# A change to a kernel

A Trainium2 kernel in raw Bass. Each change is traced through the code before it is run; then its result is given, and at the end why.

## The inputs

From the reference program:

~~~python
kernel_name = 'mk_gnn_preln_d4_gnn_r16_60fa2c'
~~~

The reference program's inputs, by name, type and shape:

~~~text
x: float32 [6250, 16]
src: int32 [206250]
dst: int32 [206250]
edge_attr_16: float32 [206250, 16]
edge_attr_8: float32 [206250, 8]
edge_type_90: int32 [206250]
L0_gnn_W1: float32 [16, 32]
L0_gnn_b1: float32 [32]
L0_gnn_W2: float32 [32, 16]
L0_gnn_b2: float32 [16]
L1_gnn_W_msg: float32 [16, 256]
L1_gnn_b_msg: float32 [256]
L1_gnn_W_attn: float32 [16, 256]
L1_gnn_b_attn: float32 [256]
L2_gnn_Ws: float32 [16, 16]
L2_gnn_Wa: float32 [1, 48]
L2_gnn_weight: float32 [30, 16, 16]
L2_gnn_w_comp: float32 [90, 30]
L3_gnn_root_w: float32 [16, 16]
L3_gnn_root_b: float32 [16]
L3_gnn_edge_w: float32 [8, 256]
L3_gnn_edge_b: float32 [256]
~~~

## The kernel

This version passes the check below. Parts that the changes do not touch are left out, as marked.

~~~python
import concourse.bass as bass
from concourse import mybir
from contextlib import ExitStack
N, E, F = 6250, 206250, 16
P = 125
C = E // P
J = N // P
R = 90
NB = 30
D8 = 8
BL = 50
NBL = C // BL
HALF = (NBL - 1) // 2
B1 = 10
NB1 = C // B1
THIRD = NB1 // 3
GROUPS = (2, 2, 2)
NG3 = len(GROUPS)
AT = sum(GROUPS)
NA = B1 - AT
SUB = 33
SUBW = C // SUB
MAXES = 2 * B1 - 1
CH = F * F
ROW = 3 * CH
AR = 35200
KX = 6 * F + 3
TW = F + 1
K9 = D8 + 1
PW = F * K9
BIG = 1e38
FAR = 1.0e6
EPS = 1e-5
NARROW = ("conv1", "conv2", "rel", "nn")
WIDTH = {"conv1": F, "conv2": F, "rel": 2 * F, "nn": F}
GROW = {"conv1": F, "conv2": F, "rel": TW, "nn": PW}
PICKED = NARROW
ROOTS = ("deg", "ln1", "ln2", "ln3", "ln4")
PARTS = 3
LANES = 8
NG = (J + LANES - 1) // LANES
Q4 = 4
CHUNKS = {"conv1": (3, 3), "conv2": (4, 3), "rel": (3, 3), "nn": (3, 3)}
NQ = {L: sum(c) for L, c in CHUNKS.items()}
XP = {L: Q4 * n for L, n in NQ.items()}
NP = {L: BL - n for L, n in XP.items()}
TRI = 3
NTRI = XP["nn"] // TRI
NPAIR = XP["rel"] // 2
HC = XP["rel"] // 2
PUTS = {"conv1": 1, "conv2": 1, "rel": 2, "nn": 0}
QW = Q4 * P
def graph_layers(nc, A, out):
    f32, i32, bf16, fp16 = mybir.dt.float32, mybir.dt.int32, mybir.dt.bfloat16, mybir.dt.float16
    ALU, ACT, AX = mybir.AluOpType, mybir.ActivationFunctionType, mybir.AxisListType
    X = AX.X
    ctx = ExitStack()
    with ctx:
        def sb(name, shape, dt=f32):
            return ctx.enter_context(nc.sbuf_tensor(name, shape, dt))
        def dram(name, shape, dt=f32):
            return nc.dram_tensor(name, shape, dt).ap()
        sems = {}
        def S(name):
            if name not in sems:
                sems[name] = ctx.enter_context(nc.semaphore(name))
            return sems[name]
        def pooled(L):
            return NP[L]
        def total(L, key):
            nq = NQ[L]
            codes = 48 if L == "rel" else 32
            return {"g0": 16 * pooled(L) * (HALF + 1), "g1": 16 * pooled(L) * HALF,
                    "r0": 16 * (HALF + 1), "r1": 16 * HALF, "run": NBL, "hg": 16, "hs": 16,
                    "ns": 16 * J, "merged": 1, "tt": 1, "cs": 1, "cb": 1,
                    "code0": codes * (HALF + 1), "code1": codes * HALF, "tb": 1,
                    "oh": 2 * NBL, "acc": nq * NBL, "mk": nq * NBL,
                    "sum": nq * NBL, "put": PUTS[L] * NBL}[key]
        def upto(L, key, value):
            return value + sum(total(M, key) for M in NARROW[:NARROW.index(L)])
# ... lines 81 to 114 left out
        gdst = sb("gdst", [P, F])
        srci = sb("srci", [P, C], i32)
        irel = sb("irel", [P, C], i32)
        TB = sb("TB", [P, PARTS, J * F], bf16)
        lane = sb("lane", [128, NG + 1])
        lanei = sb("lanei", [128, 2], i32)
        fold = sb("fold", [128, TW])
# ... lines 122 to 127 left out
        arena = sb("arena", [128, AR])
        def ar(a, n):
            return arena[0:P, a:a + n]
        SR = ar(22400, 2 * BL * 2 * F)
        EA = ar(25600, 2 * BL * F)
        def one_hots(L, ats):
            return [ar(at, NG * q * QW // 2).bitcast(bf16).rearrange("p (g c) -> p g c", g=NG)
                    for at, q in zip(ats, CHUNKS[L])]
        def codes(L, ats):
            return [arena[:, at:at + XP[L] * P // 2].bitcast(fp16) for at in ats]
        def masks(at):
            return arena[:, at:at + 3 * QW].rearrange("p (s c) -> p s c", s=3)
        GC = ar(0, 2 * BL * F).rearrange("p (s t w) -> p s t w", s=2, t=BL)
        GR = ar(0, 2 * NP["rel"] * TW).rearrange("p (s t w) -> p s t w", s=2, t=NP["rel"])
        HW = ar(900, BL * TW).rearrange("p (t w) -> p t w", t=BL)
        HS = ar(1760, 2 * XP["rel"] * TW).rearrange("p (s t w) -> p s t w", s=2, t=XP["rel"])
        TR2 = ar(4940, HC * CH)
        OT = [arena[0:R, at:at + HC * P // 2].bitcast(bf16) for at in (8012, 8762)]
        TI = [arena[:, at:at + XP["rel"] * P // 2].bitcast(fp16) for at in (30100, 31600)]
        GN = ar(0, 2 * NP["nn"] * PW).rearrange("p (s t w) -> p s t w", s=2, t=NP["nn"])
        GB = {"conv1": GC, "conv2": GC, "rel": GR, "nn": GN}
# ... lines 149 to 152 left out
        V = ar(2580, BL * TW)
        MR = V[:, 0:BL * F].rearrange("p (t c) -> p t c", t=BL)
        SC2 = V[:, BL * F:BL * TW]
        TM = ar(8988, XP["nn"] * PW)
        MN = ar(12444, BL * F).rearrange("p (t c) -> p t c", t=BL)
        E9 = ar(13244, 2 * BL * K9).rearrange("p (s t k) -> p s t k", s=2, k=K9)
        OH = {"conv1": one_hots("conv1", (7250, 16000)), "conv2": one_hots("conv2", (7250, 16000)),
              "rel": one_hots("rel", (9520, 14770)), "nn": one_hots("nn", (14144, 27200))}
        PI = {"conv1": codes("conv1", (27200, 28950)), "conv2": codes("conv2", (27200, 28950)),
              "rel": codes("rel", (20020, 25600)), "nn": codes("nn", (19394, 20894))}
        LI = {"conv1": codes("conv1", (30700, 32450)), "conv2": codes("conv2", (30700, 32450)),
              "rel": codes("rel", (27100, 28600)), "nn": codes("nn", (24000, 32450))}
        MK = {"conv1": masks(1600), "conv2": masks(1600), "rel": masks(3440), "nn": masks(7488)}
        o = 0
        XS = ar(o, 3 * B1 * ROW).rearrange("p (s a t c) -> p s a t c", s=3, a=3, t=B1); o += 3 * B1 * ROW
        GH = ar(o, 3 * B1 * F).rearrange("p (s t f) -> p s t f", s=3, t=B1); o += 3 * B1 * F
        XT = arena[0:KX, o:o + 3 * B1 * P // 2].bitcast(bf16).rearrange("p (s c) -> p s c", s=3); o += 3 * B1 * P // 2
        W6 = arena[0:KX, o:o + CH].bitcast(bf16); o += CH
        KR = ar(o, 3 * 2 * B1).rearrange("p (s t k) -> p s t k", s=3, k=2); o += 6 * B1
        neg = ar(o, P); o += P
        DC = ar(o, CH); o += CH
        SC = ar(o, 2 * CH).rearrange("p (a c) -> p a c", a=2); o += 2 * CH
        PB_END = o + 3 * NA * 2 * CH
        PB = ar(o, 3 * NA * 2 * CH).rearrange("p (s t a c) -> p s t a c", s=3, t=NA, a=2)
        CT = arena[:, o:o + 6 * P].rearrange("p (a c) -> p a c", a=6); o += 6 * P
        YT = arena[:, o:o + 6 * 126].rearrange("p (a c) -> p a c", a=6); o += 6 * 126
        FT = arena[:, o:o + 4 * P].rearrange("p (a c) -> p a c", a=4); o += 4 * P
        CB = ar(o, ROW); o += ROW
        HG = ar(o, ROW); o += ROW
        HM = ar(o, 3 * CH).rearrange("p (a c) -> p a c", a=3); o += 3 * CH
# ... lines 183 to 187 left out
        NODE = ar(0, 2 * 5 * ROW).rearrange("p (s j c) -> p s j c", s=2, j=5)
# ... lines 189 to 202 left out
        CQ = 15
# ... lines 204 to 206 left out
        TR = arena[0:P, 0:4 * R * TW].rearrange("p (s c) -> p s c", s=4)
        TP = arena[0:P, 0:J * (PW + F)].rearrange("p (j c) -> p j c", j=J)
        HT32 = arena[0:2 * F, 0:J * P]
        XN = ar(8000, J * 48).bitcast(bf16).rearrange("p (j k) -> p j k", k=6 * F)
        NT6 = arena[0:6 * F, 10500:10500 + J * P // 2].bitcast(bf16)
        WR6 = arena[0:6 * F, 13700:13700 + R * TW // 2].bitcast(bf16)
        WRB = arena[0:F, 14500:14500 + 3 * R * TW // 2].bitcast(bf16).rearrange("p (a c) -> p a c", a=3)
        NS = ar(20000, J * 2 * F)
        nodeT = arena[0:F, 22000:22000 + J * P]
        PS = ctx.enter_context(nc.psum_tensor("PS", [128, 4096], f32))
# ... lines 217 to 233 left out
        def nodes(t):
            return t.rearrange("(p j) f -> p (j f)", p=P)
        def edges(t):
            return t.rearrange("(p c) -> p c", p=P)
        def edges_w(t):
            return t.rearrange("(p c) f -> p (c f)", p=P)
        def flat(t):
            return t.rearrange("p j f -> p (j f)")
        ea16 = edges_w(A["edge_attr_16"])
        ea8 = edges_w(A["edge_attr_8"])
        def blocks(step, half, fori):
            step(0, 0, 0, True)
            step(1, 1, 0, True)
            with fori(1, half) as k:
                step(2 * k, 0, k, False)
                step(2 * k + 1, 1, k, False)
            step(2 * half, 0, half, False)
        def lagged(step, half, fori):
            step(0, 0, 0, True, None)
            step(1, 1, 0, True, (0, 0, 0, True))
            step(2, 0, 1, False, (1, 1, 0, True))
            with fori(1, half - 1) as k:
                step(2 * k + 1, 1, k, False, (2 * k, 0, k, False))
                step(2 * k + 2, 0, k + 1, False, (2 * k + 1, 1, k, False))
            step(2 * half - 1, 1, half - 1, False, (2 * half - 2, 0, half - 1, False))
            step(2 * half, 0, half, False, (2 * half - 1, 1, half - 1, False))
        def wide_dma(eng, to, of, sem):
            for a, b in ((0, 112), (112, P)):
                eng.dma_start(to[a:b], of[a:b]).then_inc(S(sem), 16)
        def triples(step, fori):
            for s in range(3):
                step(s, s, 0, True)
            with fori(1, THIRD) as k:
                for s in range(3):
                    step(3 * k + s, s, k, False)
        block = ctx.enter_context(nc.Block())
        @block.sync
        def _(sp):
# ... lines 272 to 316 left out
            sp.dma_start(w3[:, 0:PW].rearrange("i (o k) -> i o k", k=K9)[:, :, D8:K9],
                         A["L3_gnn_edge_b"].rearrange("(o i) -> i o", i=F).unsqueeze(2), allow_slow_non_contiguous=True).then_inc(S("l_w3"), 16)
            sp.dma_start(w3[:, PW:PW + F], A["L3_gnn_root_w"]).then_inc(S("l_w3"), 16)
            sp.wait_ge(S("l_w3"), 16 * 10)
            for a in range(LANES):
                sp.dma_start(foldw[a * F:(a + 1) * F, :], w3[:, 0:PW]).then_inc(S("l_w3"), 16)
            def narrow(L):
                def step(b, s, k, first):
                    if L == "rel" and not first:
                        sp.wait_ge(S("n_ot"), 2 * (b - 1))
                    elif not first:
                        sp.wait_ge(S("n_mk"), upto(L, "mk", NQ[L] * (b - 1)))
                    at, n = b * (BL * P) + NP[L] * P, XP[L] * P
                    if L == "rel":
# ... lines 331 to 347 left out
            sp.wait_ge(S("h_conv2"), 1)
            sp.dma_start(nodes(d_tab["conv2"]), flat(h)).then_inc(S("tab_conv2"), 16)
            narrow("conv2")
            sp.wait_ge(S("h_soft"), 1)
# ... lines 352 to 356 left out
            for n, part in enumerate((0, 1, 2, 0, 1, 0)):
                sp.dma_start(W6[n * F:(n + 1) * F, :], W1B[0:F, part, :]).then_inc(S("l_w6"), 16)
            for part in range(3):
                sp.dma_start(W6[6 * F + part:6 * F + part + 1, :], W1B[F:F + 1, part, :]).then_inc(S("l_w6"), 16)
            sp.wait_ge(S("wrel"), 1)
            sp.dma_start(d_w.rearrange("a r o -> r a o"), small[0:R, 640:896].rearrange("r (a o) -> r a o", a=F))\
# ... lines 363 to 372 left out
            def features(b, s):
                sp.dma_start(XT[:, s, :], d_x6[:, bass.ds(b * (B1 * P), B1 * P)]).then_inc(S(f"soft_x{s}"), 16)
            def flags(b, s):
                sp.dma_start(KR[:, s], edges_w(d_kr)[:, bass.ds(b * (2 * B1), 2 * B1)].rearrange("p (t k) -> p t k", k=2))\
                    .then_inc(S(f"soft_k{s}"), 16)
            def put(b, s, a, t, n):
                wide_dma(sp, edges_w(d_soft[a])[:, bass.ds(b * (B1 * CH) + t * CH, n * CH)],
                         XS[:, s, a, t:t + n, :].rearrange("p t c -> p (t c)"), f"soft_s{s}")
            def store(b, s, done):
                sp.wait_ge(S("soft_sum"), (B1 - 1) * b + B1 // 2)
                put(b, s, 1, 0, B1 // 2)
                put(b, s, 2, 0, B1 // 2)
                put(b, s, 0, 0, B1)
                sp.wait_ge(S("soft_done"), done)
                put(b, s, 1, B1 // 2, B1 // 2)
                put(b, s, 2, B1 // 2, B1 // 2)
            def soft(b, s, k, first, last=False):
                if not last:
                    if not first or s >= 1:
                        sp.wait_ge(S("soft_mm"), NG3 * b)
                    features(b + 2, (s + 2) % 3)
                if not first:
                    sp.wait_ge(S("soft_done"), b - 2)
                flags(b, s)
                if not first or s == 2:
                    store(b - 2, (s + 1) % 3, b - 1)
# ... lines 399 to 410 left out
            for n, part in enumerate((0, 1, 2, 0, 1, 0)):
                sp.dma_start(WR6[n * F:(n + 1) * F, :], WRB[:, part, :]).then_inc(S("l_w6"), 16)
            for j in range(J):
                sp.wait_ge(S("rel_act"), 2 * (j + 1))
# ... lines 415 to 420 left out
            sp.wait_ge(S("nn_rows"), 1)
            sp.dma_start(d_nn.rearrange("(p j) c -> p j c", p=P), TP[:, :, 0:PW]).then_inc(S("tab_nn"), 16)
            sp.wait_ge(S("tab_nn"), 16)
            narrow("nn")
# ... lines 425 to 428 left out
        def _(gp):
# ... lines 430 to 438 left out
            def gather(dst, table, index, sem):
                gp.indirect_dma_start(out=dst, out_offset=None, in_=table,
                                      in_offset=bass.IndirectOffsetOnAxis(ap=index, axis=0)).then_inc(S(sem), 16)
            def scatter(table, index, src, sem):
                gp.indirect_dma_start(out=table, out_offset=bass.IndirectOffsetOnAxis(ap=index, axis=0), in_=src,
                                      in_offset=None, bounds_check=table.shape[0] - 1, oob_is_err=False).then_inc(S(sem), 16)
            gp.wait_ge(S("q1"), 1)
            gp.wait_ge(S("d_sub"), 16)
# ... lines 447 to 509 left out
        def _(act):
            def store_runs(L):
                w = WIDTH[L]
                run = edges_w(d_run[L])
                return lambda b, s: act.dma_start(run[:, bass.ds(b * (BL * w), BL * w)],
                                                  SR[:, s * BL * w:(s + 1) * BL * w]).then_inc(S(f"n_r{s}"), 16)
            act.wait_ge(S("l_dst"), 32)
            act.dma_start(first_dst[:, :], edges(A["dst"])[:, 0:1], allow_slow_non_contiguous=True).then_inc(S("l_fd"), 16)
            def root(name):
                act.wait_ge(S("root_var"), ROOTS.index(name) + 1)
                act.activation(st2[:, :], st1[:, :], ACT.Sqrt).then_inc(S("root_std"), 1)
# ... lines 521 to 528 left out
            def put(L, b, s):
                act.wait_ge(S("n_sum"), upto(L, "sum", NQ[L] * (b + 1)))
                act.activation(GC[:, s, NP[L]:BL, :], PS[0:P, 3584:3584 + XP[L] * F].rearrange("p (t f) -> p t f", f=F),
                               ACT.Copy).then_inc(S("n_put"), 1)
            def pooled_rows(b, s, k, first):
                act.wait_ge(S(f"n_g{s}"), upto("rel", f"g{s}", 16 * NP["rel"] * (k + 1)))
                if not (first and s == 0):
                    act.wait_ge(S("n_run"), upto("rel", "run", b))
                act.activation(HW[:, 0:NP["rel"], :], GR[:, s], ACT.Copy).then_inc(S("n_gc"), 1)
            def put_half(b, s, first, c):
                act.wait_ge(S("n_sum"), upto("rel", "sum", NQ["rel"] * b + CHUNKS["rel"][0] * (c + 1)))
                if not first:
                    act.wait_ge(S("n_run"), upto("rel", "run", b - 1))
                act.activation(HS[:, s, c * HC:(c + 1) * HC, :],
                               PS[0:P, 3584 + c * HC * TW:3584 + (c + 1) * HC * TW].rearrange("p (t f) -> p t f", f=TW),
                               ACT.Copy).then_inc(S("n_put"), 1)
            def edge_rows(b, s, k, first):
                act.wait_ge(S(f"ea_{s}"), 16 * (HALF + 1 - s) + 16 * (k + 1))
                if not first:
                    act.wait_ge(S("n_run"), upto("nn", "run", b - 1))
                act.activation(E9[:, s, :, 0:D8], EA[:, s * BL * D8:(s + 1) * BL * D8].rearrange("p (t k) -> p t k", k=D8),
                               ACT.Copy).then_inc(S("n_e9"), 1)
            def x6_out(b, s, k, first, g):
                i = 5 * s + g
                act.wait_ge(S("x6_tr"), 5 * b + g + 1)
                if not first or i >= 2:
                    act.wait_ge(S(f"x6_{i % 2}"), 80 * k + 16 * (i // 2))
                bank = PS[0:KX, (i % 2) * 1024:(i % 2) * 1024 + B1 * 64].bitcast(bf16)\
                    .rearrange("p (t c) -> p t c", t=B1)
                act.activation(X6T[:, i % 2, :].rearrange("p (t c) -> p t c", t=B1), bank[:, :, 0:P],
                               ACT.Copy).then_inc(S("x6_ev"), 1)
                act.wait_ge(S("x6_ev"), 5 * b + g + 1)
                act.dma_start(d_x6[:, bass.ds(b * (BL * P) + g * (B1 * P), B1 * P)], X6T[:, i % 2, :])\
                    .then_inc(S(f"x6_{i % 2}"), 16)
            def picked(L):
# ... lines 564 to 585 left out
                if L == "nn":
                    act.wait_ge(S("n_tb"), upto(L, "tb", 1))
                lagged(step, HALF, act.Fori)
                if L == "rel":
# ... lines 590 to 602 left out
            for n in range((J + 3) // 4):
                act.wait_ge(S("t1"), n + 1)
                w = min(4, J - 4 * n) * P
                act.activation(nodeT[:, n * 500:n * 500 + w], PS[0:F, (n % 2) * 512:(n % 2) * 512 + w],
# ... lines 607 to 615 left out
            def scaled(b, s, k, t):
                n = t - AT
                act.wait_ge(S("soft_am"), NA * b + n + 1)
                if n == 0:
                    act.wait_ge(S(f"soft_g{s}"), 16 * B1 * (k + 1))
                    if not isinstance(b, int) or b >= 3:
                        act.wait_ge(S("soft_num"), 5 * (b - 2))
                bank = PS[0:P, (4 + n % 2) * 512:(5 + n % 2) * 512].rearrange("p (a i o) -> p i a o", a=2, i=F)
                for i in range(F):
                    ins = act.activation(PB[:, s, n].rearrange("p a (i o) -> p i a o", i=F)[:, i], bank[:, i], ACT.Copy,
                                         scale=GH[:, s, t, i:i + 1])
                ins.then_inc(S("soft_ap"), 1)
# ... lines 628 to 658 left out
            for n in range((J + 7) // 8):
                act.wait_ge(S("t2"), n + 1)
                w = min(8, J - 8 * n)
                bank = PS[0:6 * F, (n % 2) * 512:(n % 2 + 1) * 512].bitcast(bf16).rearrange("p (j c) -> p j c", j=8)
# ... lines 663 to 686 left out
            act.wait_ge(S("nn_ev"), (J + 2) // 3)
            act.activation(tmp2[:, :, :], TP[:, :, PW:PW + F], ACT.Copy).then_inc(S("nn_rows"), 1)
            picked("nn")
        @block.tensor
        def _(pe):
# ... lines 692 to 719 left out
            def carries(L, slot):
                w = WIDTH[L]
                pe.wait_ge(S("n_run"), upto(L, "run", NBL))
                tail = SR[:, slot * BL * w:(slot + 1) * BL * w].rearrange("p (t f) -> p t f", f=w)[:, BL - 1, :]
                pe.transpose(PS[0:w, 3072:3072 + P], tail, ident[0:P, 0:P]).then_inc(S("n_tt"), 1)
                pe.wait_ge(S("n_cs"), upto(L, "cs", 1))
                pe.transpose(PS[0:P, 3584:3584 + w], carryT[0:w, 0:P], ident[0:w, 0:w]).then_inc(S("n_cb"), 1)
            def node_transposes(sem, ready):
                pe.wait_ge(S(ready), 1)
                for n in range((J + 3) // 4):
                    if n >= 2:
                        pe.wait_ge(S(sem + "_ev"), n - 1)
                    for j in range(4 * n, min(4 * n + 4, J)):
                        ins = pe.transpose(PS[0:F, (n % 2) * 512 + (j % 4) * P:(n % 2) * 512 + (j % 4 + 1) * P],
                                           h[:, j, :], ident[0:P, 0:P])
                    ins.then_inc(S(sem), 1)
            def split_tr(b, s, k, first, g):
                i = 5 * s + g
                if g == 0:
                    pe.wait_ge(S("split"), b + 1)
                if not first or i >= 2:
                    pe.wait_ge(S("x6_ev"), 5 * b + g - 1)
                bank = PS[0:KX, (i % 2) * 1024:(i % 2) * 1024 + B1 * 64].bitcast(bf16)\
                    .rearrange("p (t c) -> p t c", t=B1)
                for t in range(B1):
                    ins = pe.transpose(bank[:, t, 0:P], X6[:, g * B1 + t, 0:KX], identb[0:P, 0:P])
                ins.then_inc(S("x6_tr"), 1)
            def pick(L, b, q, start):
# ... lines 748 to 753 left out
                    pe.wait_ge(S("n_mk"), upto(L, "mk", nq * b + q - 2))
                elif not start:
                    pe.wait_ge(S("n_mk"), upto(L, "mk", nq * (b - 1) + nq - 2 + (q - nq) % 3))
                for n, g in enumerate((0, NG - 1, *range(1, NG - 1))):
                    w = min(LANES, J - g * LANES) * F
                    for part in range(PARTS):
                        ins = pe.matmul(PS[0:w, 2048 + (q % 3) * 512:2048 + (q % 3) * 512 + QW],
                                        TB[:, part, g * LANES * F:g * LANES * F + w], OH[L][i][:, g, at:at + QW],
                                        start=n == 0 and part == 0, stop=n == NG - 1 and part == PARTS - 1)
                ins.then_inc(S("n_acc"), 1)
            def sum_lanes(L, b, q, start):
                if L == "rel" and (q == CHUNKS[L][0] or q == 0 and not start):
                    pe.wait_ge(S("n_put"), upto(L, "put", 2 * b + q // CHUNKS[L][0]))
                elif L != "nn" and q == 0 and not start:
                    pe.wait_ge(S("n_put"), upto(L, "put", b))
                pe.wait_ge(S("n_mk"), upto(L, "mk", NQ[L] * b + q + 1))
                for t in range(q * Q4, q * Q4 + Q4):
                    lanes = MK[L][:, q % 3, t % Q4 * P:(t % Q4 + 1) * P]
                    if L == "nn":
                        u = t // TRI
                        if t % TRI == 0 and (u >= 4 or not start):
                            pe.wait_ge(S("n_pr"), NPAIR * NBL + NTRI * b + u - 3)
                        at = (u % 4) * 512 + (t % TRI) * PW
                        ins = pe.matmul(PS[0:P, at:at + PW], lanes, foldw[:, :], start=True, stop=True)
                    else:
                        w = GROW[L]
                        ins = pe.matmul(PS[0:P, 3584 + t * w:3584 + (t + 1) * w], lanes, fold[:, 0:w], start=True, stop=True)
                ins.then_inc(S("n_sum"), 1)
            def type_weights(b, j, start):
# ... lines 783 to 785 left out
                for u in (2 * j, 2 * j + 1):
                    if u >= 4 or not start:
                        pe.wait_ge(S("n_pr"), NPAIR * b + u - 3)
                    for t in (2 * u, 2 * u + 1):
                        at = (u % 4) * 512 + t % 2 * CH
# ... lines 791 to 794 left out
            def picked(L):
                pe.wait_ge(S("n_tb"), upto(L, "tb", 1))
                nq = NQ[L]
                def step(b, s, k, first, last):
# ... lines 799 to 838 left out
            def products(b, s, k, g):
                if g == 0:
                    pe.wait_ge(S(f"soft_x{s}"), 16 * (k + 1))
                    if not isinstance(b, int) or b > 0:
                        pe.wait_ge(S("soft_prod"), NG3 * b)
                if g == 2:
                    pe.wait_ge(S("soft_prod"), NG3 * b + 1)
                for n in range(GROUPS[g]):
                    bank, t = 2 * (g % 2) + n, 2 * g + n
                    ins = pe.matmul(PS[0:P, bank * 512:(bank + 1) * 512], XT[:, s, t * P:(t + 1) * P],
                                    W6[:, :], start=True, stop=True)
                ins.then_inc(S("soft_mm"), 1)
            def scalable(b, s, k, t):
                n = t - AT
                if n == 0:
                    pe.wait_ge(S(f"soft_x{s}"), 16 * (k + 1))
                if not isinstance(b, int) or NA * b + n >= 2:
                    pe.wait_ge(S("soft_ap"), NA * b + n - 1)
                pe.matmul(PS[0:P, (4 + n % 2) * 512:(5 + n % 2) * 512], XT[:, s, t * P:(t + 1) * P],
                          W6[:, :], start=True, stop=True).then_inc(S("soft_am"), 1)
            def soft(b, s, k, first, left):
# ... lines 860 to 865 left out
                for n in range(6):
                    if n == 4 and left >= 2:
                        scalable(b + 2, (s + 2) % 3, k + (s >= 1), AT)
                    if n == 4 and left >= 1:
                        products(b + 1, ahead, k1, 2)
                    pe.wait_ge(S("soft_max"), MAXES * b + min(B1 + 1 + 2 * n, MAXES))
                    if not first or 6 * s + n >= 2:
                        pe.wait_ge(S("soft_exp"), 6 * b + n - 1)
# ... lines 874 to 908 left out
            for n in range((J + 7) // 8):
# ... lines 910 to 912 left out
                for j in range(8 * n, min(8 * n + 8, J)):
                    ins = pe.transpose(bank[:, j % 8, 0:P], XN[:, j, :], identb[0:P, 0:P])
                ins.then_inc(S("t2"), 1)
            pe.wait_ge(S("l_w6"), 16 * 15)
            pe.wait_ge(S("t2_ev"), (J + 7) // 8)
# ... lines 918 to 945 left out
        def _(dve):
            v = nc.vector
            count = [0]
            def link(ins):
                count[0] += 1
                ins.then_inc(S("dve"), 1)
                dve.wait_ge(S("dve"), count[0])
            def bc(ap, n):
                return ap.unsqueeze(2).broadcast_to([ap.shape[0], ap.shape[1], n])
            def mid(ap, n):
                return ap.unsqueeze(1).broadcast_to([ap.shape[0], n, ap.shape[1]])
            link(v.memset(ones[:, :], 1.0))
            dve.wait_ge(S("pw"), 1)
            v.memset(hv[:, 3:4], float(E)).then_inc(S("cst"), 1)
            dve.wait_ge(S("id"), 2)
            v.tensor_copy(identb[:, :], ident[:, :])
# ... lines 962 to 1014 left out
            link(v.tensor_scalar(has[:, :], qf[:, :], 0.5, None, ALU.is_gt))
            v.tensor_scalar(st1[:, :], qf[:, :], 1.0, None, ALU.add).then_inc(S("root_var"), 1)
            dve.wait_ge(S("root_std"), 1)
            link(v.reciprocal(dinv[:, :], st2[:, :]))
# ... lines 1019 to 1041 left out
            v.tensor_copy(small[0:R, 640:640 + F * F], PS[0:R, 2560:2560 + F * F]).then_inc(S("wrel"), 1)
            v.tensor_scalar(diag[:, :], ident[0:P, 0:P], one_run[:, 0:1], None, ALU.mult).then_inc(S("diag"), 1)
            dve.wait_ge(S("run_p"), 1)
            link(v.tensor_copy(runT[:, :], PS[:, 3072:3072 + P]))
            v.tensor_scalar(resT[:, :], runT[:, :], 1.0, BIG, ALU.subtract, ALU.mult).then_inc(S("setup"), 1)
            def norm(name, done):
                link(v.tensor_reduce(qf[:, :], x[:, :, :], X, ALU.add))
# ... lines 1049 to 1084 left out
                def own_link(i):
                    n[0] += 1
                    i.then_inc(own, 1)
                    dve.wait_ge(own, 8 * b + n[0])
# ... lines 1089 to 1100 left out
            def picked(L):
# ... lines 1102 to 1104 left out
                def one_hot(b, s, k, i, lo, hi):
                    if lo == 0 and i == 0:
                        dve.wait_ge(S(f"n_code{s}"), upto(L, f"code{s}", (48 if L == "rel" else 32) * (k + 1)))
                    if lo == 0 and (not isinstance(b, int) or b > 0):
                        dve.wait_ge(S("n_acc"), upto(L, "acc", nq * (b - 1) + sum(CHUNKS[L][:i + 1])))
                    at, n = sum(CHUNKS[L][:i]) * QW, CHUNKS[L][i] * QW
                    for c in range(lo, hi):
                        ins = v.tensor_scalar(OH[L][i][:, c, :], PI[L][s][0:P, at:at + n], lane[0:P, c:c + 1], None, ALU.is_equal)
                    if hi == NG:
                        ins.then_inc(S("n_oh"), 1)
                def mask(b, s, q, start):
                    dve.wait_ge(S("n_acc"), upto(L, "acc", nq * b + q + 1))
                    if q >= 3:
                        dve.wait_ge(S("n_sum"), upto(L, "sum", nq * b + q - 2))
                    elif not start:
                        dve.wait_ge(S("n_sum"), upto(L, "sum", nq * (b - 1) + nq - 2 + (q - nq) % 3))
                    v.scalar_tensor_tensor(MK[L][:, q % 3, :], LI[L][s][:, q * QW:(q + 1) * QW], lane[:, NG:NG + 1],
                                           PS[:, 2048 + (q % 3) * 512:2048 + (q % 3) * 512 + QW],
                                           ALU.is_equal, ALU.mult).then_inc(S("n_mk"), 1)
                def scans(b, s, k, first, lo, hi):
                    if lo == 0:
                        if L in ("conv1", "conv2"):
                            dve.wait_ge(S(f"n_g{s}"), upto(L, f"g{s}", 16 * NP[L] * (k + 1)))
                            dve.wait_ge(S("n_put"), upto(L, "put", b + 1))
                        if not first or s == 1:
                            dve.wait_ge(S("n_run"), upto(L, "run", b))
                        if not first:
                            dve.wait_ge(S(f"n_r{s}"), upto(L, f"r{s}", 16 * k))
                    for f in range(lo, hi):
                        if L == "nn":
                            data = MN[:, :, f]
                        elif L == "rel":
                            data = MR[:, :, f] if f < F else HW[:, :, f - F]
                        else:
                            data = GC[:, s, :, f]
                        ins = v.tensor_tensor_scan(r[:, s, :, f], keep[:, bass.ds(b * BL, BL)], data,
                                                   0.0 if first and s == 0 else r[:, 1 - s, BL - 1:BL, f],
                                                   ALU.mult, ALU.add)
                    if hi == w:
                        ins.then_inc(S("n_run"), 1)
                def product(b, s, u):
                    if u == 0:
                        dve.wait_ge(S("n_e9"), b + 1)
                    dve.wait_ge(S("n_sum"), upto(L, "sum", nq * b + (TRI * u + TRI - 1) // Q4 + 1))
                    at = (u % 4) * 512
                    v.tensor_tensor(TM[:, u * TRI * PW:(u + 1) * TRI * PW].rearrange("p (t o k) -> p t o k", t=TRI, k=K9),
                                    PS[0:P, at:at + TRI * PW].rearrange("p (t o k) -> p t o k", t=TRI, k=K9),
                                    E9[:, s, NP[L] + u * TRI:NP[L] + (u + 1) * TRI, :].unsqueeze(2).broadcast_to([P, TRI, F, K9]),
                                    ALU.mult).then_inc(S("n_pr"), 1)
                def messages(b, s, k):
                    n, own = NP[L], S("n_dve")
                    dve.wait_ge(S("n_pr"), NPAIR * NBL + NTRI * (b + 1))
                    v.tensor_reduce(MN[:, n:BL, :], TM.rearrange("p (t o k) -> p t o k", o=F, k=K9), X, ALU.add)
                    dve.wait_ge(S(f"n_g{s}"), upto(L, f"g{s}", 16 * n * (k + 1)))
                    rows = GN[:, s].rearrange("p t (o k) -> p t o k", k=K9)
                    v.tensor_tensor(rows, rows, E9[:, s, 0:n, :].unsqueeze(2).broadcast_to([P, n, F, K9]),
                                    ALU.mult).then_inc(own, 1)
                    dve.wait_ge(own, 12 * NBL + 2 * b + 1)
                    v.tensor_reduce(MN[:, 0:n, :], rows, X, ALU.add).then_inc(own, 1)
                    dve.wait_ge(own, 12 * NBL + 2 * b + 2)
                def type_hot(b, s, c):
                    if c or not isinstance(b, int) or b > 0:
                        dve.wait_ge(S("n_w"), NPAIR * (b - 1) + NPAIR // 2 * (c + 1)) if not isinstance(b, int) or b > 0 else None
                    v.tensor_scalar(OT[c][:, :], TI[s][0:R, c * HC * P:(c + 1) * HC * P], lane[0:R, 0:1], None, ALU.is_equal)\
                        .then_inc(S("n_ot"), 1)
                def relate(b, s, j):
# ... lines 1171 to 1175 left out
                    for u in (2 * j, 2 * j + 1):
                        dve.wait_ge(S("n_w"), NPAIR * b + u + 1)
                        at = (u % 4) * 512
                        to = (2 * u - c * HC) * CH
                        v.tensor_tensor(TR2[:, to:to + 2 * CH].rearrange("p (t o i) -> p t o i", t=2, i=F),
                                        PS[0:P, at:at + 2 * CH].rearrange("p (t o i) -> p t o i", t=2, i=F),
                                        HS[:, s, 2 * u:2 * u + 2, 0:F].unsqueeze(2).broadcast_to([P, 2, F, F]),
                                        ALU.mult).then_inc(S("n_pr"), 1)
                def fold_inputs(b, c):
                    dve.wait_ge(S("n_pr"), NPAIR * b + NPAIR // 2 * (c + 1))
                    at = NP["rel"] + c * HC
                    v.tensor_reduce(HW[:, at:at + HC, 0:F], TR2.rearrange("p (t o i) -> p t o i", o=F, i=F), X, ALU.add)\
                        .then_inc(S("n_dve"), 1)
                def gate(b, s):
                    n, own = NP["rel"], S("n_dve")
                    dve.wait_ge(S("n_gc"), b + 1)
                    v.tensor_tensor(SC2[:, 0:n], HW[:, 0:n, F], gate_e[:, bass.ds(b * BL, n)], ALU.add)
                    v.tensor_tensor(SC2[:, n:BL], HS[:, s, :, F], gate_e[:, bass.ds(b * BL + n, BL - n)], ALU.add).then_inc(own, 1)
                    dve.wait_ge(own, 8 * NBL + 4 * b + 3)
                    v.tensor_tensor(MR, HW[:, :, 0:F], bc(SC2, F), ALU.mult).then_inc(own, 1)
                    dve.wait_ge(own, 8 * NBL + 4 * b + 4)
# ... lines 1197 to 1229 left out
                def step(b, s, k, first, last):
                    final = isinstance(b, int) and b == NBL - 1
                    mask(b, s, 0, not last)
                    if L == "nn" and last:
                        product(last[0], last[1], 4)
                    one_hot(b, s, k, 1, 0, 4)
                    mask(b, s, 1, not last)
                    if L == "nn" and last:
                        product(last[0], last[1], 5)
                    one_hot(b, s, k, 1, 4, NG)
                    mask(b, s, 2, not last)
                    if L == "nn" and last:
                        product(last[0], last[1], 6)
                        product(last[0], last[1], 7)
                        messages(*last[0:3])
                    if not final:
                        one_hot(b + 1, 1 - s, k + s, 0, 0, 4)
                    mask(b, s, 3, not last)
                    if L == "nn":
                        product(b, s, 0)
                    if not final:
                        one_hot(b + 1, 1 - s, k + s, 0, 4, NG)
                    if last:
                        scans(*last, 0, 4)
                    for q in range(4, nq):
                        mask(b, s, q, not last)
                        if L == "nn":
                            for u in ((1,), (2, 3))[q - 4]:
                                product(b, s, u)
                        if last and q == 4:
                            scans(*last, 4, F)
# ... lines 1261 to 1272 left out
                h0 = h[:, :, :].rearrange("p j f -> p (j f)")
                t1 = tmp[:, :, :].rearrange("p j f -> p (j f)")
                t2 = tmp2[:, :, :].rearrange("p j f -> p (j f)")
                link(v.tensor_copy(TB[:, 0, :], h0))
                link(v.tensor_tensor(t1, h0, TB[:, 0, :], ALU.subtract))
                link(v.tensor_copy(TB[:, 1, :], t1))
                link(v.tensor_tensor(t2, t1, TB[:, 1, :], ALU.subtract))
                v.tensor_copy(TB[:, 2, :], t2).then_inc(S("n_tb"), 1)
                one_hot(0, 0, 0, 0, 0, NG)
                lagged(step_rel if L == "rel" else step, HALF, dve.Fori)
                if L == "rel":
# ... lines 1284 to 1289 left out
                    fold_inputs(NBL - 1, 1)
                    gate(NBL - 1, 0)
                if L == "nn":
                    for u in range(4, NTRI):
                        product(NBL - 1, 0, u)
                    messages(NBL - 1, 0, HALF)
                scans(NBL - 1, 0, HALF, False, 0, w)
# ... lines 1297 to 1319 left out
            for n in range(3):
                v.tensor_copy(W1B[:, n, :], W1F).then_inc(S("w1_parts"), 1)
                dve.wait_ge(S("w1_parts"), n + 1)
                if n < 2:
                    link(v.tensor_tensor(W1F, W1F, W1B[:, n, :], ALU.subtract))
            v.tensor_scalar(neg, ident[0:P, 0:P], -1.0, None, ALU.mult).then_inc(S("neg"), 1)
            link(v.memset(XS[:, 2, 0, B1 - 1, :], -BIG))
            link(v.memset(XS[:, 2, 1:3, B1 - 1, :], 0.0))
            def maxima(b, s):
                for n in range(MAXES):
# ... lines 1330 to 1344 left out
                    yield
            def product(b, s, g, a):
                n, t, at = GROUPS[g], 2 * g, 2 * (g % 2) * 512
                if a == 0:
                    dve.wait_ge(S("soft_mm"), NG3 * b + g + 1)
                v.tensor_tensor(XS[:, s, 1 + a, t:t + n, :].rearrange("p t (i o) -> p t i o", i=F),
                                PS[0:P, at:at + n * 512].rearrange("p (t a i o) -> p t a i o", a=2, i=F, o=F)[:, :, a],
                                GH[:, s, t:t + n, :].unsqueeze(3).broadcast_to([P, n, F, F]),
                                ALU.mult).then_inc(S("soft_prod" if a else "soft_at"), 1)
            def sums(b, s):
                def weigh(t):
                    dve.wait_ge(S("soft_exp"), 6 * b + (B1 - t) // 2)
                    rows = XS[:, s, 2, t:t + 2, :] if t < AT else PB[:, s, t - AT:t - AT + 2, 1, :]
                    v.tensor_tensor(XS[:, s, 2, t:t + 2, :], rows,
                                    XS[:, s, 1, t:t + 2, :], ALU.mult).then_inc(S("soft_num"), 1)
                weigh(0)
                yield
                dve.wait_ge(S("soft_exp"), 6 * b + 6)
                dve.wait_ge(S("soft_done"), b) if not isinstance(b, int) or b > 0 else None
                v.tensor_tensor(SC, XS[:, (s + 2) % 3, 1:3, B1 - 1, :], mid(DC, 2),
                                ALU.mult).then_inc(S("soft_carry"), 1)
# ... lines 1366 to 1415 left out
            for a in range(2):
                link(v.tensor_tensor_scan(YT[:, a, 1:P + 1], resT[:, :], CT[:, a, :], -BIG, ALU.add, ALU.max))
                link(v.tensor_tensor(FT[:, a, :], YT[:, a, 0:P], resT[:, :], ALU.add))
                link(v.tensor_tensor(FT[:, a, :], FT[:, a, :], YT[:, a, 1:P + 1], ALU.subtract))
                v.tensor_tensor(FT[:, 2 + a, :], CT[:, a, :], YT[:, a, 1:P + 1], ALU.subtract).then_inc(S("cd"), 1)
            dve.wait_ge(S("ce"), 1)
            for a in range(2):
# ... lines 1423 to 1429 left out
            v.tensor_tensor(HM[:, 0, :], HG[:, 0:CH], HM[:, 2, :], ALU.subtract)
            v.tensor_tensor(HM[:, 1, :], CB[:, 0:CH], HM[:, 2, :], ALU.subtract).then_inc(S("hd"), 1)
            dve.wait_ge(S("he"), 1)
            for part, m in ((HG, 0), (CB, 1)):
# ... lines 1434 to 1485 left out
_OUTS = [((N, F), 'float32')]
def kernel(**inputs):
# ... lines 1488 to 1493 left out
    for name in sorted(inputs):
        a = _np.ascontiguousarray(inputs[name])
        arrays[f"in_{name}"] = a
        args[name] = nc.dram_tensor(f"in_{name}", a.shape, _mybir.dt.from_np(a.dtype), kind="ExternalInput").ap()
    out = nc.dram_tensor("out_0", _OUTS[0][0], _mybir.dt.float32, kind="ExternalOutput").ap()
# ... lines 1499 to 1502 left out
~~~

## The check

Each version is built for the chip and then run in the instruction-level simulator with its race detector on. The run must end, and the outputs must be finite and agree with the reference within bounds. A version can fail by a data race, a semaphore race, a deadlock, NaN or inf, wrong values, a read of memory that it has not written, or a refusal by the build. The simulator fills memory that was never written with NaN and refuses most reads of bytes that still belong to an earlier tile. The race detector takes semaphore waits and drains, with what follows from them, as order. Queue order serves between TensorE's matmuls and transposes, except in the row-tile case below; on another engine it does not order a compute instruction's write after an earlier compute instruction's read, whatever the distance. It also counts as data races, when nothing orders them, two engines on one PSUM bank and 32-partition quadrant, reads included; two matmuls from different row tiles of one tiling mode into one bank and quadrant; and two Pool instructions in which different Q7 cores both read or both write the same 16 partitions, the cores being counted from each operand's start partition. A wait on an engine's compute instruction covers its earlier compute instructions. Most reads of SBUF or PSUM bytes last written under another tensor's name are refused, padding included.

## Change 1, to the kernel above

~~~diff
--- before.py
+++ after.py
@@ -23,7 +23,7 @@
 MAXES = 2 * B1 - 1
 CH = F * F
 ROW = 3 * CH
-AR = 35200
+AR = 36288
 KX = 6 * F + 3
 TW = F + 1
 K9 = D8 + 1
@@ -40,9 +40,9 @@
 LANES = 8
 NG = (J + LANES - 1) // LANES
 Q4 = 4
-CHUNKS = {"conv1": (3, 3), "conv2": (4, 3), "rel": (3, 3), "nn": (3, 3)}
+CHUNKS = {"conv1": (4, 3), "conv2": (4, 3), "rel": (3, 3), "nn": (4, 3)}
 NQ = {L: sum(c) for L, c in CHUNKS.items()}
-XP = {L: Q4 * n for L, n in NQ.items()}
+XP = {"conv1": 26, "conv2": 28, "rel": 24, "nn": 27}
 NP = {L: BL - n for L, n in XP.items()}
 TRI = 3
 NTRI = XP["nn"] // TRI
@@ -50,6 +50,10 @@
 HC = XP["rel"] // 2
 PUTS = {"conv1": 1, "conv2": 1, "rel": 2, "nn": 0}
 QW = Q4 * P
+def picked_cols(L, q):
+    return P * min(Q4, XP[L] - Q4 * q)
+def chunk_cols(L, i):
+    return sum(picked_cols(L, q) for q in range(sum(CHUNKS[L][:i]), sum(CHUNKS[L][:i + 1])))
 def graph_layers(nc, A, out):
     f32, i32, bf16, fp16 = mybir.dt.float32, mybir.dt.int32, mybir.dt.bfloat16, mybir.dt.float16
     ALU, ACT, AX = mybir.AluOpType, mybir.ActivationFunctionType, mybir.AxisListType
@@ -115,7 +119,7 @@
         gdst = sb("gdst", [P, F])
         srci = sb("srci", [P, C], i32)
         irel = sb("irel", [P, C], i32)
-        TB = sb("TB", [P, PARTS, J * F], bf16)
+        TB = sb("TB", [P, PARTS, NG * LANES * F], bf16)
         lane = sb("lane", [128, NG + 1])
         lanei = sb("lanei", [128, 2], i32)
         fold = sb("fold", [128, TW])
@@ -131,10 +135,10 @@
         SR = ar(22400, 2 * BL * 2 * F)
         EA = ar(25600, 2 * BL * F)
         def one_hots(L, ats):
-            return [ar(at, NG * q * QW // 2).bitcast(bf16).rearrange("p (g c) -> p g c", g=NG)
-                    for at, q in zip(ats, CHUNKS[L])]
+            return [ar(at, NG * ((chunk_cols(L, i) + 1) // 2)).bitcast(bf16).rearrange("p (g c) -> p g c", g=NG)
+                    for i, at in enumerate(ats)]
         def codes(L, ats):
-            return [arena[:, at:at + XP[L] * P // 2].bitcast(fp16) for at in ats]
+            return [arena[:, at:at + (XP[L] * P + 1) // 2].bitcast(fp16)[:, 0:XP[L] * P] for at in ats]
         def masks(at):
             return arena[:, at:at + 3 * QW].rearrange("p (s c) -> p s c", s=3)
         GC = ar(0, 2 * BL * F).rearrange("p (s t w) -> p s t w", s=2, t=BL)
@@ -153,16 +157,16 @@
         V = ar(2580, BL * TW)
         MR = V[:, 0:BL * F].rearrange("p (t c) -> p t c", t=BL)
         SC2 = V[:, BL * F:BL * TW]
-        TM = ar(8988, XP["nn"] * PW)
-        MN = ar(12444, BL * F).rearrange("p (t c) -> p t c", t=BL)
-        E9 = ar(13244, 2 * BL * K9).rearrange("p (s t k) -> p s t k", s=2, k=K9)
+        TM = ar(8124, XP["nn"] * PW)
+        MN = ar(12012, BL * F).rearrange("p (t c) -> p t c", t=BL)
+        E9 = ar(12812, 2 * BL * K9).rearrange("p (s t k) -> p s t k", s=2, k=K9)
         OH = {"conv1": one_hots("conv1", (7250, 16000)), "conv2": one_hots("conv2", (7250, 16000)),
-              "rel": one_hots("rel", (9520, 14770)), "nn": one_hots("nn", (14144, 27200))}
+              "rel": one_hots("rel", (9520, 14770)), "nn": one_hots("nn", (13712, 26400))}
         PI = {"conv1": codes("conv1", (27200, 28950)), "conv2": codes("conv2", (27200, 28950)),
-              "rel": codes("rel", (20020, 25600)), "nn": codes("nn", (19394, 20894))}
+              "rel": codes("rel", (20020, 25600)), "nn": codes("nn", (20712, 31216))}
         LI = {"conv1": codes("conv1", (30700, 32450)), "conv2": codes("conv2", (30700, 32450)),
-              "rel": codes("rel", (27100, 28600)), "nn": codes("nn", (24000, 32450))}
-        MK = {"conv1": masks(1600), "conv2": masks(1600), "rel": masks(3440), "nn": masks(7488)}
+              "rel": codes("rel", (27100, 28600)), "nn": codes("nn", (32904, 34592))}
+        MK = {"conv1": masks(1600), "conv2": masks(1600), "rel": masks(3440), "nn": masks(6624)}
         o = 0
         XS = ar(o, 3 * B1 * ROW).rearrange("p (s a t c) -> p s a t c", s=3, a=3, t=B1); o += 3 * B1 * ROW
         GH = ar(o, 3 * B1 * F).rearrange("p (s t f) -> p s t f", s=3, t=B1); o += 3 * B1 * F
@@ -754,12 +758,12 @@
                     pe.wait_ge(S("n_mk"), upto(L, "mk", nq * b + q - 2))
                 elif not start:
                     pe.wait_ge(S("n_mk"), upto(L, "mk", nq * (b - 1) + nq - 2 + (q - nq) % 3))
-                for n, g in enumerate((0, NG - 1, *range(1, NG - 1))):
-                    w = min(LANES, J - g * LANES) * F
+                w = picked_cols(L, q)
+                for g in range(NG):
                     for part in range(PARTS):
-                        ins = pe.matmul(PS[0:w, 2048 + (q % 3) * 512:2048 + (q % 3) * 512 + QW],
-                                        TB[:, part, g * LANES * F:g * LANES * F + w], OH[L][i][:, g, at:at + QW],
-                                        start=n == 0 and part == 0, stop=n == NG - 1 and part == PARTS - 1)
+                        ins = pe.matmul(PS[:, 2048 + (q % 3) * 512:2048 + (q % 3) * 512 + w],
+                                        TB[:, part, g * LANES * F:(g + 1) * LANES * F], OH[L][i][:, g, at:at + w],
+                                        start=g == 0 and part == 0, stop=g == NG - 1 and part == PARTS - 1)
                 ins.then_inc(S("n_acc"), 1)
             def sum_lanes(L, b, q, start):
                 if L == "rel" and (q == CHUNKS[L][0] or q == 0 and not start):
@@ -767,13 +771,13 @@
                 elif L != "nn" and q == 0 and not start:
                     pe.wait_ge(S("n_put"), upto(L, "put", b))
                 pe.wait_ge(S("n_mk"), upto(L, "mk", NQ[L] * b + q + 1))
-                for t in range(q * Q4, q * Q4 + Q4):
+                for t in range(q * Q4, min(q * Q4 + Q4, XP[L])):
                     lanes = MK[L][:, q % 3, t % Q4 * P:(t % Q4 + 1) * P]
                     if L == "nn":
                         u = t // TRI
-                        if t % TRI == 0 and (u >= 4 or not start):
-                            pe.wait_ge(S("n_pr"), NPAIR * NBL + NTRI * b + u - 3)
-                        at = (u % 4) * 512 + (t % TRI) * PW
+                        if t % TRI == 0 and (u >= 3 or not start):
+                            pe.wait_ge(S("n_pr"), NPAIR * NBL + NTRI * b + u - 2)
+                        at = (u % 3) * 512 + (t % TRI) * PW
                         ins = pe.matmul(PS[0:P, at:at + PW], lanes, foldw[:, :], start=True, stop=True)
                     else:
                         w = GROW[L]
@@ -955,6 +959,7 @@
             def mid(ap, n):
                 return ap.unsqueeze(1).broadcast_to([ap.shape[0], n, ap.shape[1]])
             link(v.memset(ones[:, :], 1.0))
+            link(v.memset(TB[:, :, J * F:], 0.0))
             dve.wait_ge(S("pw"), 1)
             v.memset(hv[:, 3:4], float(E)).then_inc(S("cst"), 1)
             dve.wait_ge(S("id"), 2)
@@ -1107,9 +1112,9 @@
                         dve.wait_ge(S(f"n_code{s}"), upto(L, f"code{s}", (48 if L == "rel" else 32) * (k + 1)))
                     if lo == 0 and (not isinstance(b, int) or b > 0):
                         dve.wait_ge(S("n_acc"), upto(L, "acc", nq * (b - 1) + sum(CHUNKS[L][:i + 1])))
-                    at, n = sum(CHUNKS[L][:i]) * QW, CHUNKS[L][i] * QW
+                    at, n = sum(CHUNKS[L][:i]) * QW, chunk_cols(L, i)
                     for c in range(lo, hi):
-                        ins = v.tensor_scalar(OH[L][i][:, c, :], PI[L][s][0:P, at:at + n], lane[0:P, c:c + 1], None, ALU.is_equal)
+                        ins = v.tensor_scalar(OH[L][i][:, c, 0:n], PI[L][s][0:P, at:at + n], lane[0:P, c:c + 1], None, ALU.is_equal)
                     if hi == NG:
                         ins.then_inc(S("n_oh"), 1)
                 def mask(b, s, q, start):
@@ -1118,8 +1123,9 @@
                         dve.wait_ge(S("n_sum"), upto(L, "sum", nq * b + q - 2))
                     elif not start:
                         dve.wait_ge(S("n_sum"), upto(L, "sum", nq * (b - 1) + nq - 2 + (q - nq) % 3))
-                    v.scalar_tensor_tensor(MK[L][:, q % 3, :], LI[L][s][:, q * QW:(q + 1) * QW], lane[:, NG:NG + 1],
-                                           PS[:, 2048 + (q % 3) * 512:2048 + (q % 3) * 512 + QW],
+                    n = picked_cols(L, q)
+                    v.scalar_tensor_tensor(MK[L][:, q % 3, 0:n], LI[L][s][:, q * QW:q * QW + n], lane[:, NG:NG + 1],
+                                           PS[:, 2048 + (q % 3) * 512:2048 + (q % 3) * 512 + n],
                                            ALU.is_equal, ALU.mult).then_inc(S("n_mk"), 1)
                 def scans(b, s, k, first, lo, hi):
                     if lo == 0:
@@ -1146,7 +1152,7 @@
                     if u == 0:
                         dve.wait_ge(S("n_e9"), b + 1)
                     dve.wait_ge(S("n_sum"), upto(L, "sum", nq * b + (TRI * u + TRI - 1) // Q4 + 1))
-                    at = (u % 4) * 512
+                    at = (u % 3) * 512
                     v.tensor_tensor(TM[:, u * TRI * PW:(u + 1) * TRI * PW].rearrange("p (t o k) -> p t o k", t=TRI, k=K9),
                                     PS[0:P, at:at + TRI * PW].rearrange("p (t o k) -> p t o k", t=TRI, k=K9),
                                     E9[:, s, NP[L] + u * TRI:NP[L] + (u + 1) * TRI, :].unsqueeze(2).broadcast_to([P, TRI, F, K9]),
@@ -1231,22 +1237,23 @@
                     final = isinstance(b, int) and b == NBL - 1
                     mask(b, s, 0, not last)
                     if L == "nn" and last:
-                        product(last[0], last[1], 4)
+                        product(last[0], last[1], 6)
                     one_hot(b, s, k, 1, 0, 4)
+                    if L == "nn" and last:
+                        product(last[0], last[1], 7)
                     mask(b, s, 1, not last)
+                    one_hot(b, s, k, 1, 4, NG)
                     if L == "nn" and last:
-                        product(last[0], last[1], 5)
-                    one_hot(b, s, k, 1, 4, NG)
+                        product(last[0], last[1], 8)
                     mask(b, s, 2, not last)
                     if L == "nn" and last:
-                        product(last[0], last[1], 6)
-                        product(last[0], last[1], 7)
                         messages(*last[0:3])
                     if not final:
                         one_hot(b + 1, 1 - s, k + s, 0, 0, 4)
                     mask(b, s, 3, not last)
                     if L == "nn":
                         product(b, s, 0)
+                        product(b, s, 1)
                     if not final:
                         one_hot(b + 1, 1 - s, k + s, 0, 4, NG)
                     if last:
@@ -1254,7 +1261,7 @@
                     for q in range(4, nq):
                         mask(b, s, q, not last)
                         if L == "nn":
-                            for u in ((1,), (2, 3))[q - 4]:
+                            for u in ((2, 3), (4,), (5,))[q - 4]:
                                 product(b, s, u)
                         if last and q == 4:
                             scans(*last, 4, F)
@@ -1273,11 +1280,11 @@
                 h0 = h[:, :, :].rearrange("p j f -> p (j f)")
                 t1 = tmp[:, :, :].rearrange("p j f -> p (j f)")
                 t2 = tmp2[:, :, :].rearrange("p j f -> p (j f)")
-                link(v.tensor_copy(TB[:, 0, :], h0))
-                link(v.tensor_tensor(t1, h0, TB[:, 0, :], ALU.subtract))
-                link(v.tensor_copy(TB[:, 1, :], t1))
-                link(v.tensor_tensor(t2, t1, TB[:, 1, :], ALU.subtract))
-                v.tensor_copy(TB[:, 2, :], t2).then_inc(S("n_tb"), 1)
+                link(v.tensor_copy(TB[:, 0, 0:J * F], h0))
+                link(v.tensor_tensor(t1, h0, TB[:, 0, 0:J * F], ALU.subtract))
+                link(v.tensor_copy(TB[:, 1, 0:J * F], t1))
+                link(v.tensor_tensor(t2, t1, TB[:, 1, 0:J * F], ALU.subtract))
+                v.tensor_copy(TB[:, 2, 0:J * F], t2).then_inc(S("n_tb"), 1)
                 one_hot(0, 0, 0, 0, 0, NG)
                 lagged(step_rel if L == "rel" else step, HALF, dve.Fori)
                 if L == "rel":
@@ -1290,7 +1297,7 @@
                     fold_inputs(NBL - 1, 1)
                     gate(NBL - 1, 0)
                 if L == "nn":
-                    for u in range(4, NTRI):
+                    for u in range(6, NTRI):
                         product(NBL - 1, 0, u)
                     messages(NBL - 1, 0, HALF)
                 scans(NBL - 1, 0, HALF, False, 0, w)
~~~

### Trace

1. Hunks in order.
   - `AR` becomes 36288.
   - `CHUNKS` for conv1 and nn becomes (4, 3), and `XP` becomes the literals 26, 28, 24, 27.
   - New helpers are `picked_cols` and `chunk_cols`.
   - `TB` widens from 800 to 896 columns.
   - `one_hots` and `codes` round their sizes up.
   - `TM`, `MN`, `E9` and the nn entries of `OH`, `PI`, `LI`, `MK` move in the arena.
   - `pick` always writes 128 PSUM partitions and a variable width, with groups in plain order.
   - `sum_lanes` and `product` use three banks (`u % 3`) instead of four.
   - A memset of the `TB` pad is added.
   - `one_hot` and `mask` take partial widths.
   - `step` reorders nn products; the `TB` fill is sliced; the epilogue starts at 6.

2. Derived counts: P=125, J=50, NG=7, NBL=33, QW=500, PW=144. NQ is 7, 7, 6, 7. NP is 24, 22, 26, 23. NTRI = 27//3 = 9. `picked_cols` for q=6 gives 2·125=250 for conv1, 500 for conv2 and 375 for nn. `chunk_cols` is 2000 then 1250, 1500, 1375. `total` and `upto` go through `NQ` and `NP`, so the cumulative bases move with them. rel's NPAIR stays 12.

3. nn arena, in words.
   - `GN` is 2·23·144 = 6624, so 0–6624; `MK` 6624–8124; `TM` 27·144 = 3888, to 12012.
   - `MN` ends at 12812 and `E9` at 13712. `OH[0]` is 7·1000, to 20712.
   - `PI[0]` is (3375+1)/2 = 1688, to 22400. For nn, `SR` uses 2·50·16, to 24000.
   - `EA` is read as `s * BL * D8`, 800 words, 25600–26400. `OH[1]` is 7·688 = 4816, 26400–31216.
   - `PI[1]` ends at 32904, and the `LI` slots at 34592 and 36280, under 36288.

   There is no overlap among these buffers. The tail of `EA`'s declared 1600 words is covered by `OH[1]`, but the printed nn reader stays in its first 800.

4. Could an early nn write hit still-live earlier data? `MK` now covers 6624–8124, inside `TP` (0–8000). `sp` stores `TP` and waits `sp.wait_ge(S("tab_nn"), 16)` before `narrow("nn")`. It had waited `nn_rows`, which follows the ScalarE read of `TP`. The one-hots wait for `n_code`, raised by those later loads, and masks follow `n_acc`. `PI[0]` touches `nodeT` at 22000–22400, whose results also pass through `TP`. The chain through `tab_nn` closes both.

5. conv1 arena: `OH[0]` 7250–14250 and `OH[1]` 16000 + 7·625 = 20375. Codes are 1625 words at 27200, 28950, 30700 and 32450, ending at 34075. These are conv2's bounds or smaller. Whether an unseen buffer lies at 12500–14250 only during conv1 (definitions near `V` are left out) cannot be read.

6. Are unwritten bytes read? `TB` group 6 reads columns 768–896. `link(v.memset(TB[:, :, J * F:], 0.0))` writes 800–896 under the same name, and `n_tb` comes later on VectorE and is what `pe` waits on. For nn chunk 1, `OH[:, c, 0:n]` writes 1375 of 1376 columns; PE's last slice presumably ends at 1000+375 (the line setting `at` is left out). `PI` reads 2000+1375 = 3375, the exact code width. `MK` gets 375 columns at q=6, and lanes t=24..26 read exactly three blocks of 125. For conv1, t=24 and 25 read 250. All covered.

7. `pick` legality: the stationary operand is 125 × 128, the moving one at most 500 columns, and the output 128 partitions in one bank. `start` on g=0, part 0 clears the whole bank's bits and overwrites; the other 20 matmuls accumulate. The Trainium skill's accumulation rule on PSUM holds, and with full M no partial quadrant remains. Padding lanes come out as finite zeros.

8. Slot waits at nq=7. `pick` q=0 waits mk 7(b−1)+5+(−7 mod 3 = 2) = 7b, the mask of q=6, the last user of slot 0. q=1 gives 7(b−1)+5 (q=4) and q=2 gives +6 (q=5). Right, and the same arithmetic serves the sum waits of `mask`. `one_hot` for chunk 0 waits acc 7(b−1)+4.

9. Three banks: triple u reuses the bank of u−3. The wait `NTRI * b + u - 2` at b=0, u=3 asks for product 0. At b=1, u=0 it asks for 7 products, so u=6 of block 0, which held bank 0. At u=2 it asks for 9, so u=8. Nine is divisible by three, so the bank phase does not drift. In the other direction, `product` waits for sum (3u+2)//4+1: u=0→1, 1→2, 2→3, 3→3, 4→4, 5→5, 6→6, 7→6, 8→7. The q=6 sum finishes u=8. PE and VectorE never hold one of these banks together.

10. Can the tighter waits deadlock? Triples start at t=0, 3 (q0); 6 (q1); 9 (q2); 12, 15 (q3); 18 (q4); 21 (q5); 24 (q6). So sum(b,0) needs previous product 7, issued before mask 1. sum 1 needs previous product 8, before mask 2. sum 2 needs product 0, after mask 3. sum 3 needs product 2, after mask 4. sum 4 needs product 3, after mask 4; sum 5 product 4, after mask 5; sum 6 product 5, after mask 6.

11. Hence pick 3 must precede sum 2 on PE, and pick 4 must precede sum 3. PE's `step` is left out. In the passing version sum 3 started u=5 and needed product 1, issued only after mask 4, so pick 4 already preceded sum 3. Its sum 4 likewise needed product 2, after mask 5. At those places PE picks at least one ahead of its sums. The unseen loop is shared by layers and untouched; an even lag supplies pick 3 before sum 2, though no printed line states it.

12. The block edge: mask(b,0) waits sum(b−1,6), which needs product 5 of b−1, issued after mask 6 there, and nothing from block b. conv2 already runs with seven quarters and this same mask-0 wait. Then product 6 needs sum 5 and product 8 needs sum 6, both already done. Middle trip: product 5 after mask 6 needs sum 4, which needs product 3. No cycle appears with a lag of one or two.

13. Product order: in `step` they run 0,1 / 2,3 / 4 / 5, then 6, 7, 8 in the next step, and `messages` waits 9 per block. The epilogue `range(6, NTRI)` issues the last three. `TM` is rewritten by product 0 only after `messages` waited on `own` for a later VectorE instruction, which covers the `TM` reduction. `E9` indices run 23+27 = 50. The `((2, 3), (4,), (5,))` tuple matches q=4, 5, 6.

14. conv1 `put`: PSUM 3584 + 26·16 = 4000, inside the bank; `GC` rows 24–50 match. Space grows by 4352 + 576 bytes per partition; the full total cannot be formed from the printed lines.

15. Weighing: every printed count, address and bank agrees. The riskiest new access is the three-bank reuse in `sum_lanes`, closed by `NPAIR * NBL + NTRI * b + u - 2` and the products' order in `step`. Remaining doubt lies in PE's hidden order (a deadlock) and in hidden arena buffers. The forecast is a pass.

Verdict before the run: it passes the check (chance of passing: 82 in 100).

### Result

The version passed the check. It also gave the right result on a Trainium2 chip.

## Why change 1 passed

A near version failed with a data race:

~~~text
PsumBankConflict: PSUM bank conflict (core 0): PE WRITE(PS) and the earlier DVE READ(PS) both use PSUM bank 0, partitions 0-31, and nothing orders them: the earlier instruction is DVE instruction #12227 and engine PE is only synchronized with DVE instructions through #12216.
Prior Instruction I-30346 : DVE TensorTensor wait:S[n_sum]>=667 out=[dt.float32@arena_set+11580:[[36288, 125], [1, 432]]] in=[dt.float32@PS_set:[[4096, 125], [1, 432]], dt.float32@arena_set+13235:[[36288, 125], [9, 3], [0, 16], [1, 9]]] op=AluOpType.mult  update:S[n_pr]++1
[cut]
~~~

From that version to this one:

~~~diff
--- before.py
+++ after.py
@@ -776,7 +776,7 @@
                     if L == "nn":
                         u = t // TRI
-                        if t % TRI == 0 and (u >= 4 or not start):
-                            pe.wait_ge(S("n_pr"), NPAIR * NBL + NTRI * b + u - 3)
-                        at = (u % 4) * 512 + (t % TRI) * PW
+                        if t % TRI == 0 and (u >= 3 or not start):
+                            pe.wait_ge(S("n_pr"), NPAIR * NBL + NTRI * b + u - 2)
+                        at = (u % 3) * 512 + (t % TRI) * PW
                         ins = pe.matmul(PS[0:P, at:at + PW], lanes, foldw[:, :], start=True, stop=True)
                     else:
@@ -1153,5 +1153,5 @@
                         dve.wait_ge(S("n_e9"), b + 1)
                     dve.wait_ge(S("n_sum"), upto(L, "sum", nq * b + (TRI * u + TRI - 1) // Q4 + 1))
-                    at = (u % 4) * 512
+                    at = (u % 3) * 512
                     v.tensor_tensor(TM[:, u * TRI * PW:(u + 1) * TRI * PW].rearrange("p (t o k) -> p t o k", t=TRI, k=K9),
                                     PS[0:P, at:at + TRI * PW].rearrange("p (t o k) -> p t o k", t=TRI, k=K9),
~~~

The easiest place to break was the PSUM bank rotation of nn across a block edge. `XP["nn"]` of 27 gives nine triples per block. With `at = (u % 3) * 512` the phase repeats each block, and `NTRI * b + u - 2` waits for the product three triples back, which used the same bank. At b=1, u=0 it asks for seven products of block 0, so u=6, the previous reader of bank 0, is done.

The near version keeps `u % 4` and `u - 3`. Its named reader writes at 11580 = 8124 + 8·432, and waits 667 = 660 + 7, so it is product 8 of block 0, reading bank 0. The next PE write of bank 0 in the code is triple 0 of block 1; triple 4, the one after, waits for ten products and so for product 8. Its wait there asks for only 9 − 3 = 6 products, up to product 5, so product 8 is unordered.

The original had eight triples, a multiple of four, so `u - 3` reached the right reader.

The rule comes from the message and the Trainium skill's PSUM page: two engines on one bank and quadrant need ordering, reads included. The distances come from the code. The pass is confirmed by simulator and chip; the near version was not run on a chip.

The trace in hindsight. The forecast was right. Step 9 decided it: "Nine is divisible by three, so the bank phase does not drift" is what the near version lacks, and its b=1 counts (7 for u=0, 9 for u=2) recount correctly. Steps 10 and 12 trace the products that each sum needs, and these agree with `step`.

One detail of step 4 is false: `MK` at 6624–8124 overlaps `TP` but is not inside it, since its last 124 words lie past 8000, over `XN`, which the old `MK` at 7488–8988 also covered. 

Step 11 rested on PE's left-out `step` ("an even lag supplies pick 3 before sum 2"), as did step 12 ("a lag of one or two"). Step 5 left unseen conv1 buffers open, and step 6 presumed the left-out `at`. The pass settles these: no hang, and no overlap that altered the result.

To carry over. When the number of items per loop trip changes, check that the ring of PSUM banks divides it, or that the wait at the trip edge names the last reader of that same bank. Change the write index, the read index and the wait distance together.
